# Windowed attention, MLP, Fourier mixing and a mixture-of-experts layer

A Trainium2 kernel in raw Bass, and a series of changes to it. Each change is traced through the code, then its result is given.

The kernel keeps 2048 tokens in `x` as sixteen tiles of 128 rows and runs four stages on them: attention with relative position terms, an MLP, a Fourier block and eight routed experts. Each engine has its own program with `Fori` loops, and every order between engines comes from hand-counted semaphores in `s`. TensorE transposes and multiplies into PSUM banks of `ps`, the vector and scalar engines empty those banks, the Pool makes lower-precision copies and fills `vp`, and the sync engine moves data through DRAM. Before each stage the vector engine takes `bn_stats` and `bn_aggr` per tile, and `inv_std` turns them into `rstd` together with the scalar engine. Attention runs six head pairs over two buffers `n`, with the maxima of pair `p + 1` prepared while pair `p` is multiplied.

## The inputs

The reference program's inputs, by name, type and shape:

~~~text
x: float32 [8, 16, 16, 192]
L0_conv_qkv_w: float32 [576, 192]
L0_conv_qkv_b: float32 [576]
L0_conv_proj_w: float32 [192, 192]
L0_conv_proj_b: float32 [192]
L0_conv_rel_pos_h: float32 [27, 16]
L0_conv_rel_pos_w: float32 [27, 16]
L0_ffn_in_weight: float32 [768, 192]
L0_ffn_in_bias: float32 [768]
L0_ffn_out_weight: float32 [768, 192]
L1_conv_w1: complex64 [4, 48, 48]
L1_conv_b1: complex64 [4, 48]
L1_conv_w2: complex64 [4, 48, 48]
L1_conv_b2: complex64 [4, 48]
L1_conv_Wb: float32 [192, 192]
L1_conv_bb: float32 [192]
L1_ffn_gate_w: float32 [8, 192]
L1_ffn_w1: float32 [8, 192, 768]
L1_ffn_b1: float32 [8, 768]
L1_ffn_w2: float32 [8, 768, 192]
L1_ffn_b2: float32 [8, 192]
~~~

## The kernel

This version passes the check below. Parts that the changes do not touch are left out, as marked.

~~~python
from contextlib import ExitStack
import concourse.bass as bass
from concourse import mybir
F32 = mybir.dt.float32
BF16 = mybir.dt.bfloat16
I32 = mybir.dt.int32
ALU = mybir.AluOpType
ACT = mybir.ActivationFunctionType
X = mybir.AxisListType.X
ds = bass.ds
P = 128
NIMG = 8
SIDE = 16
TOK = SIDE * SIDE
NTOK = NIMG * TOK
NT = NTOK // P
D = 192
C = 96
WS = 14
WIN = WS * WS
NH = 12
HD = 16
NPAIR = NH // 2
MAINC = WS * SIDE
EDGE = TOK - WIN
PAD0 = P
PAD1 = WIN - PAD0
KBLK = TOK + PAD1
KCOLS = PAD0 + NIMG * KBLK
HALF = 64
KROWS = HALF + 48
AUG = 48
HID = 768
HT = HID // P
FREQ = SIDE * (SIDE // 2 + 1)
FT = FREQ // 2
NE = 8
NTILE = 39
NSLOT = NTILE * P
BIG = -1.0e30
MAX_AT = [range(3 * j, min(3 * j + 3, 20)) for j in range(7)] + [range(0)] * 3
def metaformer(nc, a, out):
    with ExitStack() as ctx:
        def sb(name, shape, dt=F32, stack=ctx):
            return stack.enter_context(nc.sbuf_tensor(name, shape, dt))
        def sem(name):
            return ctx.enter_context(nc.semaphore(name))
        def dram(name, shape, dt=F32):
            return nc.dram_tensor(name, shape, dt, kind="Internal").ap()
        ps = ctx.enter_context(nc.psum_tensor("ps", [P, 8, 512], F32))
# ... lines 51 to 135 left out
        hs = sb("hs", [P, HID])
        hts = sb("hts", [P, HT, P])
        ys = sb("ys", [P, 2, D])
        yg = sb("yg", [P, 2, 4, D])
        names = ("x_in w1_in w2_in w3_in "
                 "stat_chain var_ok sd_ok rstd_ok ones_ok zero_ok "
                 "n1 t1 xt1_ok q1_ps k1_ps v1_ps q1_ok k1_ok v1_ok k1_out0 k1_out1 q1_out kp_out vset "
                 "rel_ps relh_ok relw_ok rel_out0 rel_out1 low_ok low_out0 low_out1 "
                 "const_in lb0 lb1 lf0 lf1 v_pair vones "
                 "m_ps m_red m_turned m_row_ok m_in t_ps t_exp pv o_ok o_out "
                 "l_ao0 l_ao1 ao_r ao_ok p_ps res n4 t4 xt4_ok h_ps h_ok f_ps "
                 "a_x a_xf a_p1 a_y1 a_p2 a_y2 a_out moe_in xz "
                 "gchain g_n g_t g_xt g_ps g_exp g_both g_rank g_slot g_tab sc "
                 "xs_in0 xs_in1 e_t e_xt e_h e_g e_ht e_hts e_y e_ys y_out0 y_out1 "
                 "gath0 gath1 gath2 gath3 fin fchain stored")
        s = {n: sem(n) for n in names.split()}
        block = ctx.enter_context(nc.Block())
        def rel_done(eng, r):
            eng.wait_ge(s[("relh_ok", "relw_ok")[r % 2]], (8, 5)[r % 2] * (r // 2 + 1))
        def rel_copies(eng, copy, r):
            kind = r % 2
            out_ = rels[:, kind, :].rearrange("p (b t) -> p b t", b=NIMG)
            for j in range(4):
                eng.wait_ge(s["rel_ps"], 4 * r + j + 1)
                bank = ps[0:84, 4 * kind + j, :]
                if kind == 0:
                    rows = bank.rearrange("p (r x) -> p r x", r=4)
                    n = NIMG * WS
                    copy(out_[:, :, 4 * WS * j:4 * WS * (j + 1)].rearrange("p b (r w) -> p r b w", r=4),
                         rows[:, :, 0:n].rearrange("p r (b w) -> p r b w", b=NIMG), "relh_ok")
                    copy(out_[:, :, MAINC + 8 * j:MAINC + 8 * (j + 1)].rearrange("p b (r w) -> p r b w", r=4),
                         rows[:, :, n:P].rearrange("p r (b w) -> p r b w", b=NIMG), "relh_ok")
                else:
                    cols = bank.rearrange("p (r b h) -> p r b h", r=4, b=NIMG)
                    full = out_[:, :, 0:MAINC].rearrange("p b (h w) -> p w b h", w=WS)
                    if j < 3:
                        copy(full[:, 4 * j:4 * j + 4], cols, "relw_ok")
                    else:
                        copy(full[:, 12:14], cols[:, 0:2], "relw_ok")
                        copy(out_[:, :, MAINC:].rearrange("p b (h w) -> p w b h", w=2), cols[:, 2:4], "relw_ok")
        def key_cols(b):
            return PAD0 + b * KBLK
        @block.sync
        def _(sp):
            for j in range(4):
                sp.dma_start(x[:, 4 * j:4 * j + 4, :], a["xp"].rearrange("t p d -> p t d")[:, 4 * j:4 * j + 4, :]
                             ).then_inc(s["x_in"], 16)
            for dst, name in ((ident, "ident"), (wqkv, "wqkv"), (relh, "relh"), (relw, "relw")):
                sp.dma_start(dst[:], a[name]).then_inc(s["w1_in"], 16)
            for n in range(2):
                for e in range(2):
# ... lines 187 to 193 left out
                    sp.dma_start(ka[48:64, n, e, :], a["zero48"][0:16]).then_inc(s["const_in"], 16)
                    sp.dma_start(kb[48:64, n, e, :], a["zero48_b"][0:16]).then_inc(s["const_in"], 16)
                sp.dma_start(qa[48:64, n, :], a["zero48"][0:16, 0:NTOK]).then_inc(s["const_in"], 16)
                sp.dma_start(qb[48:64, n, :], a["zero48_b"][0:16, 0:NTOK]).then_inc(s["const_in"], 16)
            with sp.Fori(0, NIMG // 2) as it:
                for u in range(2):
                    sp.wait_ge(s["k1_ok"], 2 * it + u + 1)
                    for gq in range(2):
                        sp.dma_start(k_d[0][gq * C:(gq + 1) * C, ds(PAD0 + KBLK * u + it * (2 * KBLK), KBLK)],
                                     kst[:, u, gq, :]).then_inc(s[f"k1_out{u}"], 16)
            sp.wait_ge(s["q1_ok"], NIMG)
            for gq in range(2):
                sp.dma_start(q_d[0][gq * C:(gq + 1) * C, :], qt[:, gq, :]).then_inc(s["q1_out"], 16)
            sp.wait_ge(s["k1_ok"], NIMG + 1)
            for gq in range(2):
                sp.dma_start(k_d[0][gq * C:(gq + 1) * C, 0:PAD0], kpad[:, gq, :]).then_inc(s["kp_out"], 16)
            for r in range(4):
                gq, kind = r // 2, r % 2
                rel_done(sp, r)
                sp.dma_start(rel_d[0][kind][gq * 84:(gq + 1) * 84, :], rels[:, kind, :]).then_inc(s[f"rel_out{kind}"], 16)
            def load_pair(p, n, low):
                Q, K = (qb, kb) if low else (qa, ka)
                for e in range(2):
                    r = e * HALF
                    sq = s[("lb" if low else "lf") + str(n)]
                    sp.dma_start(Q[r:r + HD, n, :], q_d[low][ds(HD * e + 2 * HD * p, HD), :]).then_inc(sq, 16)
                    for kind in range(2):
                        sp.dma_start(Q[r + HD + WS * kind:r + HD + WS * (kind + 1), n, :],
                                     rel_d[low][kind][ds(WS * e + 2 * WS * p, WS), :]).then_inc(sq, 16)
                    sp.dma_start(K[r:r + HD, n, e, :], k_d[low][ds(HD * e + 2 * HD * p, HD), :]).then_inc(sq, 16)
            def max_rows(p, n):
                sp.wait_ge(s["m_row_ok"], 2 * p + 2)
                for e in range(2):
                    r = e * HALF + AUG - 1
                    row = qa[r:r + 1, n, :].rearrange("o (b t) -> o b t", b=NIMG)
                    for q in range(2):
                        sp.dma_start(row[:, :, 98 * q:98 * q + 98],
                                     mrow[16 * e + 8 * q:16 * e + 8 * q + 8, n, :]).then_inc(s["m_in"], 16)
                    row = qa[r:r + 1, n, :].rearrange("o (bp t) -> o bp t", bp=NIMG // 2)
                    for par in range(2):
                        sp.dma_start(row[:, :, TOK * par + WIN:TOK * par + TOK],
                                     erow[4 * e:4 * e + 4, n, HALF * par + 4:HALF * par + 64]).then_inc(s["m_in"], 16)
            for k in range(2):
                sp.wait_ge(s[f"k1_out{k}"], 16 * 2 * (NIMG // 2))
            sp.wait_ge(s["q1_out"], 32)
            sp.wait_ge(s["kp_out"], 32)
            for k in range(2):
                sp.wait_ge(s[f"rel_out{k}"], 32)
                sp.wait_ge(s[f"low_out{k}"], 16 * 12)
            load_pair(0, 0, 1)
            load_pair(0, 0, 0)
# ... lines 245 to 247 left out
            def pair_step(p, n, more, rows=True):
# ... lines 249 to 251 left out
                if rows:
                    max_rows(p + 1, 1 - n)
                sp.wait_ge(s["o_ok"], 2 * p + 2)
                for par in range(2):
                    for e in range(2):
                        r = HALF * par + 32 * e
                        src = ot[r:r + 32, :, :].rearrange("p k t -> p (k t)").rearrange("p (bp t) -> p bp t", bp=4)
                        for d, q in ((o_d, 0), (sum_d, 1)):
                            dst = d[ds(HD * e + 2 * HD * p, HD), :].rearrange("p (bp t) -> p bp t", bp=4)
                            sp.dma_start(dst[:, :, TOK * par:TOK * par + TOK],
                                         src[16 * q:16 * q + 16]).then_inc(s["o_out"], 16)
                if more:
                    load_pair(p + 2, n, 0)
            with sp.Fori(0, NPAIR // 2 - 1) as it:
                for n in range(2):
                    pair_step(2 * it + n, n, True)
            pair_step(NPAIR - 2, 0, False)
            pair_step(NPAIR - 1, 1, False, False)
            sp.wait_ge(s["o_out"], 16 * 8 * NPAIR)
            for dst, name in ((wproj, "wproj"), (win, "win"), (wout, "wout"), (wb, "wb"), (dft, "dft"), (idft, "idft"),
                              (ab1, "ab1")):
# ... lines 273 to 293 left out
            sp.dma_start(b2e[:].rearrange("p e d -> p (e d)"), a["b2e"].broadcast_to([P, NE * D])).then_inc(s["w3_in"], 16)
            sp.wait_ge(s["res"], 3 * NT // 2)
            for dst, name in ((gate, "gate"), (tri, "tri"), (rev, "rev"), (step128, "step128"),
                              (scan0, "scan0"), (tab_f, "tab_f")):
# ... lines 298 to 304 left out
            with sp.Fori(0, (NTILE - 3) // 2) as it:
                for u in range(2):
                    sp.wait_ge(s["e_t"], 2 * it + u + 1)
                    sp.dma_start(xs[:, u, :], xs_d[ds((2 + u) * P + it * (2 * P), P), :]).then_inc(s[f"xs_in{u}"], 16)
                    sp.wait_ge(s["e_ys"], 2 * it + u + 1)
                    sp.dma_start(ys_d[ds(u * P + it * (2 * P), P), :], ys[:, u, :]).then_inc(s[f"y_out{u}"], 16)
            for j in range(NTILE - 3, NTILE):
                if j + 2 < NTILE:
                    sp.wait_ge(s["e_t"], j + 1)
                    sp.dma_start(xs[:, j % 2, :], xs_d[(j + 2) * P:(j + 3) * P, :]).then_inc(s[f"xs_in{j % 2}"], 16)
                sp.wait_ge(s["e_ys"], j + 1)
                sp.dma_start(ys_d[j * P:(j + 1) * P, :], ys[:, j % 2, :]).then_inc(s[f"y_out{j % 2}"], 16)
            for j in range(4):
# ... lines 318 to 322 left out
        def _(pool):
            done = [0]
            def alone(ins):
                ins.then_inc(s["zero_ok"], 1)
                done[0] += 1
                pool.wait_ge(s["zero_ok"], done[0])
            alone(nc.gpsimd.memset(xt1[:], 0.0))
            alone(nc.gpsimd.memset(pad_x[:], 0.0))
            alone(nc.gpsimd.memset(xt1[C:C + 1, :, :, :], 1.0))
            alone(nc.gpsimd.memset(pad_x[C:C + 1, :, :], 1.0))
            alone(nc.gpsimd.memset(vp[:, :, :, :, HD:], 1.0))
            def lower(n, src, dst, rows, cols):
                pool.wait_ge(s[f"low_out{n % 2}"], 16 * (n // 2))
                nc.gpsimd.tensor_copy(low[0:rows, n % 2, 0:cols], src).then_inc(s["low_ok"], 1)
                pool.wait_ge(s["low_ok"], n + 1)
                pool.dma_start(dst, low[0:rows, n % 2, 0:cols]).then_inc(s[f"low_out{n % 2}"], 16)
            for b in range(NIMG):
                pool.wait_ge(s["k1_ok"], b + 1)
                for gq in range(2):
                    lower(2 * b + gq, kst[:, b % 2, gq, :],
                          k_d[1][gq * C:(gq + 1) * C, PAD0 + KBLK * b:PAD0 + KBLK * (b + 1)], C, KBLK)
            n = 2 * NIMG
            pool.wait_ge(s["q1_ok"], NIMG)
            for gq in range(2):
                lower(n + gq, qt[:, gq, :], q_d[1][gq * C:(gq + 1) * C, :], C, NTOK)
            pool.wait_ge(s["k1_ok"], NIMG + 1)
            for gq in range(2):
                lower(n + 2 + gq, kpad[:, gq, :], k_d[1][gq * C:(gq + 1) * C, 0:PAD0], C, PAD0)
# ... lines 351 to 353 left out
            def values(p, nbuf):
                for lo, hi, rows in ((0, 2 * NIMG, 98), (2 * NIMG, 3 * NIMG + 1, P)):
                    nc.gpsimd.tensor_copy(
                        vp[0:rows, nbuf, lo:hi, :, 0:HD],
                        v_all[0:rows, lo:hi, ds(p * 32, 32)].rearrange("p k (e d) -> p k e d", e=2)
                    ).then_inc(s["v_pair"], 1)
                    pool.wait_ge(s["v_pair"], p * 2 + (1 if lo == 0 else 2))
            pool.wait_ge(s["v1_ok"], 2 * NIMG + 1)
            values(0, 0)
            values(1, 1)
            with pool.Fori(0, NPAIR // 2 - 1) as it:
                for nbuf in range(2):
                    pool.wait_ge(s["pv"], 20 * it + 10 * nbuf + 10)
                    values(2 * it + 2 + nbuf, nbuf)
            lates = [0]
            def late_op(ins):
                ins.then_inc(s["ones_ok"], 1)
                lates[0] += 1
                pool.wait_ge(s["ones_ok"], lates[0])
            pool.wait_ge(s["o_ok"], 2 * NPAIR)
            pool.wait_ge(s["o_out"], 16 * 8 * NPAIR)
            late_op(nc.gpsimd.memset(ao[C:C + 1, :, :, :], 1.0))
            late_op(nc.gpsimd.memset(xt[C:C + 1, :, :], 1.0))
            pool.wait_ge(s["w2_in"], 16 * 11)
            late_op(nc.gpsimd.tensor_scalar(aw1[:, :, 2, :], aw1[:, :, 1, :], -1.0, None, ALU.mult))
            late_op(nc.gpsimd.tensor_scalar(aw2[:, :, 1, 0, :], aw2[:, :, 0, 1, :], -1.0, None, ALU.mult))
            pool.wait_ge(s["res"], 3 * NT // 2)
            nc.gpsimd.memset(yg[:, 0, 0, :], 0.0).then_inc(s["xz"], 1)
            pool.wait_ge(s["xz"], 1)
            nc.gpsimd.memset(ones[:], 1.0).then_inc(s["xz"], 1)
            pool.wait_ge(s["xz"], 2)
            nc.gpsimd.memset(xst[C:C + 1, :, :], 1.0).then_inc(s["xz"], 1)
            pool.wait_ge(s["xz"], 3)
            pool.wait_ge(s["g_slot"], 2)
            pool.wait_ge(s["g_n"], NT)
            pool.wait_ge(s["moe_in"], 16 * (6 + NTILE))
            for t in range(NT):
                for k in range(2):
                    nc.gpsimd.indirect_dma_start(
                        xs_d[:, :], bass.IndirectOffsetOnAxis(ap=slot_i[:, k, t:t + 1], axis=0),
                        xnm[:, t, :], None).then_inc(s["sc"], 16)
            pool.wait_ge(s["y_out0"], 16 * ((NTILE + 1) // 2))
            pool.wait_ge(s["y_out1"], 16 * (NTILE // 2))
            for t in range(NT):
                if t >= 4:
                    pool.wait_ge(s["fin"], t - 3)
                for k in range(2):
                    nc.gpsimd.indirect_dma_start(
# ... lines 402 to 404 left out
        def _(act):
            def copy(dst, src, done):
                nc.scalar.activation(dst, src, ACT.Copy).then_inc(s[done], 1)
            def deviation(n):
                act.wait_ge(s["var_ok"], n)
                nc.scalar.activation(rstd[:], rstd[:], ACT.Sqrt).then_inc(s["sd_ok"], 1)
            act.wait_ge(s["zero_ok"], 4)
            deviation(1)
            with act.Fori(0, NIMG // 2) as it:
                for u in range(2):
                    act.wait_ge(s["t1"], 2 * it + u + 1)
                    copy(xt1[0:C, u, :, 0:TOK], ps[0:C, u, :].rearrange("p (c t) -> p c t", c=2), "xt1_ok")
                for u in range(2):
                    act.wait_ge(s["q1_ps"], 2 * it + u + 1)
                    copy(qt[:, :, ds(u * TOK + it * (2 * TOK), TOK)],
                         ps[0:C, 2, :].rearrange("p (g t) -> p g t", g=2), "q1_ok")
            for r in range(4):
                if r % 2 == 1:
                    if r >= 2:
                        act.wait_ge(s["rel_out1"], 16)
                        act.wait_ge(s["low_ok"], 2 * NIMG + 4 + r - 1)
                    rel_copies(act, copy, r)
            def exps(p, n, more):
                for tu in range(20):
                    j = tu // 2
                    if tu == 16 and more:
                        turn_max(p + 1, 1 - n)
                    act.wait_ge(s["t_ps"], 20 * p + tu + 1)
                    if tu < 4:
                        e, k = tu // 2, tu % 2
                        nc.scalar.activation(pte[:, e, k, :], ps[:, 2 + tu % 2, 0:NIMG * EDGE], ACT.Exp
                                             ).then_inc(s["t_exp"], 1)
                    else:
                        if tu % 2 == 0:
                            act.wait_ge(s["pv"], 10 * p + (j - 1 if j >= 4 else 0))
                        nc.scalar.activation(pt[:, (tu - 4) % 4, :], ps[0:98, 2 + tu % 2, 0:2 * WIN], ACT.Exp
                                             ).then_inc(s["t_exp"], 1)
            def turn_max(p, n):
                act.wait_ge(s["m_turned"], p + 1)
                nc.scalar.activation(mrow[:, n, :], ps[0:32, 4, 0:98], ACT.Copy).then_inc(s["m_row_ok"], 1)
                nc.scalar.activation(erow[:, n, :], ps[0:8, 4, P:2 * P], ACT.Copy).then_inc(s["m_row_ok"], 1)
# ... lines 446 to 448 left out
                    exps(2 * it + n, n, True)
            exps(NPAIR - 2, 0, True)
            exps(NPAIR - 1, 1, False)
            deviation(2)
            act.wait_ge(s["ones_ok"], 2)
            with act.Fori(0, NIMG // 2) as it:
                act.wait_ge(s["t4"], it + 1)
                for c in range(2):
                    copy(xt[0:C, c, :], ps[0:C, c, :], "xt4_ok")
                for m in range(HT):
                    act.wait_ge(s["h_ps"], it * HT + m + 1)
                    if m == 0:
                        act.wait_ge(s["f_ps"], it * 2)
                    nc.scalar.activation(ht[:, m, :], ps[:, 2 + m % 3, :], ACT.Gelu).then_inc(s["h_ok"], 1)
            deviation(3)
            with act.Fori(0, NIMG // 2) as it:
                act.wait_ge(s["t4"], 4 + it + 1)
                for c in range(2):
                    copy(xt[0:C, c, :], ps[0:C, c, :], "xt4_ok")
                for k in range(4):
                    act.wait_ge(s["a_x"], it * 4 + k + 1)
                    copy(xf[:, k % 2, k // 2, :, :].rearrange("p r f -> p (r f)"), ps[0:C, 2 + k, 0:2 * FREQ], "a_xf")
                for k in range(4):
                    act.wait_ge(s["a_p1"], it * 4 + k + 1)
                    nc.scalar.activation(y1[:, k // 2, k % 2, :, :].rearrange("p i f -> p (i f)"),
                                         ps[0:C, 2 + k, 0:2 * FREQ], ACT.Relu,
                                         bias=ab1[:, k // 2, k % 2:k % 2 + 1]).then_inc(s["a_y1"], 1)
            deviation(4)
            for j in range(4):
                act.wait_ge(s["g_t"], j + 1)
                for c in range(2):
                    copy(xtm[:, c, :], ps[0:C, c, :], "g_xt")
            act.wait_ge(s["gchain"], 3)
            nc.scalar.activation(g["exp"][:], g["sub"][:], ACT.Exp).then_inc(s["g_exp"], 1)
            def gelu(j):
                for h in range(2):
                    act.wait_ge(s["e_h"], 2 * j + h + 1)
                    nc.scalar.activation(hs[:, 384 * h:384 * h + 384], ps[:, 1 + h, 0:384], ACT.Gelu
                                         ).then_inc(s["e_g"], 1)
            def turned(j):
                act.wait_ge(s["e_t"], j + 1)
                copy(xst[0:C, :, :], ps[0:C, 0, 0:2 * P].rearrange("p (c t) -> p c t", c=2), "e_xt")
            act.wait_ge(s["xz"], 3)
            turned(0)
            gelu(0)
# ... lines 494 to 497 left out
                    turned(2 * it + u + 2)
            gelu(NTILE - 2)
            turned(NTILE - 1)
            gelu(NTILE - 1)
        @block.vector
        def _(dve):
            def stats(t):
                nc.vector.bn_stats(stat[:, ds(t, 1), :], x[:, ds(t, 1), :]).then_inc(s["stat_chain"], 1)
            mvf = mv[:].rearrange("p t k -> p (t k)")
            def normal(dst, t):
                return nc.vector.tensor_scalar(dst, x[:, ds(t, 1), :], mvf[:, ds(t * 2, 1)], rstd[:, ds(t, 1)],
                                               ALU.subtract, ALU.mult)
            def inv_std(n, eps):
                dve.wait_ge(s["stat_chain"], 2 * NT * n - NT)
                for t in range(NT):
                    nc.vector.bn_aggr(mv[:, t, :], stat[:, t, :]).then_inc(s["stat_chain"], 1)
                dve.wait_ge(s["stat_chain"], 2 * NT * n)
                nc.vector.tensor_scalar(rstd[:], mv[:, :, 1], eps, None, ALU.add).then_inc(s["var_ok"], 1)
                dve.wait_ge(s["sd_ok"], n)
                nc.vector.reciprocal(rstd[:], rstd[:]).then_inc(s["rstd_ok"], 1)
                dve.wait_ge(s["rstd_ok"], n)
            for t in range(NT):
                dve.wait_ge(s["x_in"], 64)
                stats(t)
            inv_std(1, 1e-6)
            with dve.Fori(0, NIMG // 2) as it:
                dve.wait_ge(s["t1"], it * 2)
                for k in range(4):
                    normal(xn1[:, k // 2, k % 2:k % 2 + 1, :], it * 4 + k).then_inc(s["n1"], 1)
                for u in range(2):
                    dve.wait_ge(s["k1_ps"], 2 * it + u + 1)
                    dve.wait_ge(s[f"k1_out{u}"], it * 32)
                    dve.wait_ge(s["low_ok"], it * 4)
                    nc.vector.tensor_scalar(kst[:, u, :, :], ps[0:C, 3:5, 0:KBLK], HD ** -0.5, None, ALU.mult
                                            ).then_inc(s["k1_ok"], 1)
                    dve.wait_ge(s["v1_ps"], it * 4 + 2 * u + 1)
                    nc.vector.tensor_copy(v_all[0:98, ds(it * 4 + 2 * u, 2), :],
                                          ps[0:98, 5, 0:2 * D].rearrange("p (k d) -> p k d", k=2)).then_inc(s["v1_ok"], 1)
                    dve.wait_ge(s["v1_ps"], it * 4 + 2 * u + 2)
                    nc.vector.tensor_copy(v_all[:, ds(it * 2 + 2 * NIMG + u, 1), :], ps[:, 6, 0:D]).then_inc(s["v1_ok"], 1)
            dve.wait_ge(s["k1_ps"], NIMG + 1)
            nc.vector.tensor_scalar(kpad[:], ps[0:C, 3, 0:2 * PAD0].rearrange("p (g t) -> p g t", g=2), HD ** -0.5, None,
                                    ALU.mult).then_inc(s["k1_ok"], 1)
            dve.wait_ge(s["v1_ps"], 2 * NIMG + 1)
            nc.vector.tensor_copy(v_all[:, 3 * NIMG, :], ps[:, 5, 0:D]).then_inc(s["v1_ok"], 1)
            def copy(dst, src, done):
                nc.vector.tensor_copy(dst, src).then_inc(s[done], 1)
            for r in range(4):
                if r % 2 == 0:
                    if r >= 2:
                        dve.wait_ge(s["rel_out0"], 16)
                        dve.wait_ge(s["low_ok"], 2 * NIMG + 4 + r - 1)
                    rel_copies(dve, copy, r)
            def maxima(p, n, mu):
                dve.wait_ge(s["m_ps"], 20 * p + mu + 1)
                if mu < 16:
                    e, b = mu % 2, mu // 2
                    dst = negm[0:98, n, 16 * e + b:16 * e + b + 9:8]
                    src = ps[0:98, mu % 2, 0:2 * WIN].rearrange("p (q k) -> p q k", q=2)
                else:
                    e, hb = (mu - 16) // 2, mu % 2
                    dst = nege[:, n, 4 * e + 2 * hb:4 * e + 2 * hb + 2]
                    src = ps[:, mu % 2, :].rearrange("p (q k) -> p q k", q=2)
                nc.vector.tensor_reduce(dst, src, X, ALU.max, negate=True).then_inc(s["m_red"], 1)
            def outputs(p, k):
                dve.wait_ge(s["pv"], 10 * p + (6, 10)[k])
                if k == 0:
                    dve.wait_ge(s["o_out"], 128 * p)
                nc.vector.tensor_copy(ot[:, k, :], ps[:, 5 + k, :]).then_inc(s["o_ok"], 1)
            def pair(p, n, more):
                for j in range(10):
                    if more:
                        for mu in MAX_AT[j]:
                            maxima(p + 1, 1 - n, mu)
                    if j == 7:
                        outputs(p, 0)
                outputs(p, 1)
# ... lines 575 to 581 left out
            with dve.Fori(0, NIMG // 2) as it:
                for u in range(2):
                    dve.wait_ge(s[f"l_ao{u}"], it * 64 + 64)
                    nc.vector.reciprocal(osum[:, u], osum[:, u]).then_inc(s["ao_r"], 1)
                    dve.wait_ge(s["ao_r"], 2 * it + u + 1)
                    nc.vector.tensor_tensor(ao[0:C, u], ao[0:C, u], osum[:, u], ALU.mult).then_inc(s["ao_ok"], 1)
                    dve.wait_ge(s["p_ps"], 2 * it + u + 1)
                    xi = x[:, ds(it * 4 + 2 * u, 2), :]
                    nc.vector.tensor_tensor(xi, xi, ps[:, u, 0:2 * D].rearrange("p (k d) -> p k d", k=2), ALU.add
                                            ).then_inc(s["res"], 1)
                    dve.wait_ge(s["res"], 2 * it + u + 1)
                    for k in range(2):
                        stats(it * 4 + 2 * u + k)
            def residual(first, base_res, it):
                for k in range(2):
                    dve.wait_ge(s[first[0]], it * 2 + k + 1)
                    xi = x[:, ds(it * 4 + 2 * k, 2), :]
                    nc.vector.tensor_tensor(xi, xi, ps[:, first[1] + k, 0:2 * D].rearrange("p (k d) -> p k d", k=2), ALU.add
                                            ).then_inc(s["res"], 1)
                    dve.wait_ge(s["res"], base_res + it * 2 + k + 1)
                    for q in range(2):
                        stats(it * 4 + 2 * k + q)
            inv_std(2, 1e-5)
            with dve.Fori(0, NIMG // 2) as it:
                dve.wait_ge(s["t4"], it)
                for k in range(4):
                    normal(xn[:, k:k + 1, :], it * 4 + k).then_inc(s["n4"], 1)
                residual(("f_ps", 6), NT // 2, it)
            inv_std(3, 1e-6)
            with dve.Fori(0, NIMG // 2) as it:
                dve.wait_ge(s["a_x"], it * 4)
                for k in range(4):
                    normal(xn[:, k:k + 1, :], it * 4 + k).then_inc(s["n4"], 1)
                dve.wait_ge(s["w2_in"], 16 * 11)
                for k in range(4):
                    dve.wait_ge(s["a_p2"], it * 4 + k + 1)
                    nc.vector.tensor_tensor(y2[:, k // 2, k % 2, :], ps[0:FT, 2 + k, 0:4 * C], ab2[:], ALU.add
                                            ).then_inc(s["a_y2"], 1)
                residual(("a_out", 6), NT, it)
            inv_std(4, 1e-5)
            dve.wait_ge(s["a_out"], NIMG)
            for t in range(NT):
                nc.vector.tensor_scalar(xnm[:, t, :], x[:, t, :], mv[:, t, 0:1], rstd[:, t:t + 1],
                                        ALU.subtract, ALU.mult).then_inc(s["g_n"], 1)
            chain = [0]
            def link(ins, wait=True):
                chain[0] += 1
                ins.then_inc(s["gchain"], 1)
                if wait:
                    dve.wait_ge(s["gchain"], chain[0])
            def per8(v):
                return v.unsqueeze(2).broadcast_to([P, NT, NE])
# ... lines 634 to 643 left out
            def pick(p_, m, k_, one):
                link(red(v16[m][:], g[p_][:], X, ALU.max))
                link(tt(g["eq"][:], g[p_][:], per8(v16[m][:]), ALU.is_equal))
                link(tt(g["t"][:], g["eq"][:], rev[:], ALU.mult))
                link(red(v16[k_][:], g["t"][:], X, ALU.max))
                link(tt(g[one][:], rev[:], per8(v16[k_][:]), ALU.is_equal))
# ... lines 650 to 686 left out
            def hidden(j):
                for h in range(2):
                    dve.wait_ge(s["e_ht"], 2 * j + h + 1)
                    nc.vector.tensor_copy(hts[:, 3 * h:3 * h + 3, :],
                                          ps[:, 3 + h, 0:3 * P].rearrange("p (k t) -> p k t", k=3)).then_inc(s["e_hts"], 1)
            def result(j, u, waits):
                e = dve.value_load(texp_i[0:1, ds(j, 1)], min_val=0, max_val=NE - 1)
                dve.wait_ge(s["e_y"], j + 1)
                dve.wait_ge(s[f"y_out{u}"], waits)
                nc.vector.tensor_tensor(ys[:, u, :], ps[:, 5, 0:D], b2e[:, ds(e, 1), :].rearrange("p o d -> p (o d)"),
                                        ALU.add).then_inc(s["e_ys"], 1)
            hidden(0)
            with dve.Fori(0, (NTILE - 3) // 2) as it:
# ... lines 700 to 714 left out
        def _(pe):
            mm = nc.tensor.matmul
            def two(dst, lhs, rhs):
                mm(dst, lhs(0)[0:C], rhs(0)[0:C], start=True, stop=False)
                return mm(dst, lhs(1), rhs(1), start=False, stop=True)
            pe.wait_ge(s["w1_in"], 64)
            pe.wait_ge(s["zero_ok"], 4)
            with pe.Fori(0, NIMG // 2) as it:
                for u in range(2):
                    pe.wait_ge(s["n1"], it * 4 + 2 * u + 2)
                    pe.wait_ge(s["xt1_ok"], it * 2)
                    for k in range(2):
                        for c in range(2):
                            last = nc.tensor.transpose(ps[0:C, u, c * TOK + k * P:c * TOK + (k + 1) * P],
                                                       xn1[:, u, k, c * C:(c + 1) * C], ident[:])
                    last.then_inc(s["t1"], 1)
                for u in range(2):
                    pe.wait_ge(s["xt1_ok"], 2 * it + u + 1)
                    pe.wait_ge(s["q1_ok"], 2 * it + u)
                    for gq in range(2):
                        last = two(ps[0:C, 2, gq * TOK:(gq + 1) * TOK], lambda c: wqkv[:, c, gq * C:(gq + 1) * C],
                                   lambda c: xt1[:, u, c, 0:TOK])
                    last.then_inc(s["q1_ps"], 1)
                    pe.wait_ge(s["k1_ok"], 2 * it + u)
                    for gq in range(2):
                        last = two(ps[0:C, 3 + gq, 0:KBLK], lambda c: wqkv[:, c, D + gq * C:D + (gq + 1) * C],
                                   lambda c: xt1[:, u, c, :])
                    last.then_inc(s["k1_ps"], 1)
                    pe.wait_ge(s["v1_ok"], it * 4 + 2 * u)
                    for k in range(2):
                        last = two(ps[0:98, 5, k * D:(k + 1) * D], lambda c: xt1[:, u, c, 98 * k:98 * k + 98],
                                   lambda c: wqkv[:, c, 2 * D:])
                    last.then_inc(s["v1_ps"], 1)
                    two(ps[:, 6, 0:D], lambda c: xt1[:, u, c, WIN:KBLK], lambda c: wqkv[:, c, 2 * D:]
                        ).then_inc(s["v1_ps"], 1)
            pe.wait_ge(s["k1_ok"], NIMG)
            for gq in range(2):
                last = two(ps[0:C, 3, gq * PAD0:(gq + 1) * PAD0], lambda c: wqkv[:, c, D + gq * C:D + (gq + 1) * C],
                           lambda c: pad_x[:, c, :])
            last.then_inc(s["k1_ps"], 1)
            pe.wait_ge(s["v1_ok"], 2 * NIMG)
            two(ps[:, 5, 0:D], lambda c: pad_x[:, c, :], lambda c: wqkv[:, c, 2 * D:]).then_inc(s["v1_ps"], 1)
            pe.wait_ge(s["q1_ok"], NIMG)
            pe.wait_ge(s["k1_ok"], NIMG + 1)
            pe.wait_ge(s["v1_ok"], 2 * NIMG + 1)
            for r in range(4):
                gq, kind = r // 2, r % 2
# ... lines 762 to 801 left out
            def max_turn(p, n):
                pe.wait_ge(s["m_red"], 20 * p + 20)
                pe.wait_ge(s["m_row_ok"], 2 * p)
                nc.tensor.transpose(ps[0:32, 4, 0:98], negm[0:98, n, :], ident[0:98, 0:98])
                nc.tensor.transpose(ps[0:8, 4, P:2 * P], nege[:, n, :], ident[:]).then_inc(s["m_turned"], 1)
            def score_unit(p, n, tu):
                if tu >= 2:
                    pe.wait_ge(s["t_exp"], 20 * p + tu - 1)
                else:
                    pe.wait_ge(s["t_exp"], 20 * p)
                bank = 2 + tu % 2
                if tu < 4:
# ... lines 814 to 829 left out
            def product(p, n, w):
                pe.wait_ge(s["t_exp"], 20 * p + 2 * w + 2)
                if w < 2:
                    e = w
# ... lines 834 to 844 left out
                else:
                    b = w - 2
                    k, q, par = b // 4, (b // 2) % 2, b % 2
                    for kt in range(2):
                        for e in range(2):
                            r = HALF * par + 32 * e
                            last = mm(ps[r:r + 32, 5 + k, q * TOK:q * TOK + WIN], vp[0:98, n, 2 * b + kt, e, :],
                                      pt[:, (2 * b + e) % 4, kt * WIN:(kt + 1) * WIN], start=(kt == 0), stop=(kt == 1))
                last.then_inc(s["pv"], 1)
            def pair(p, n, more, itp):
                pe.wait_ge(s[f"lf{n}"], itp * 128 + 128)
                pe.wait_ge(s["m_in"], 128 * p + 128)
                pe.wait_ge(s["v_pair"], 2 * p + 2)
                if more:
                    pe.wait_ge(s[f"lb{1 - n}"], (itp + n) * 128 + 128)
                for j in range(10):
# ... lines 861 to 867 left out
                    if j == 1:
                        pe.wait_ge(s["o_ok"], 2 * p)
                    if j >= 1:
                        product(p, n, j - 1)
# ... lines 872 to 895 left out
            def turn(it, base_n, src):
                pe.wait_ge(s["n4"], base_n + it * 4 + 4)
                for c in range(2):
                    for k in range(4):
                        last = nc.tensor.transpose(ps[0:C, c, k * P:(k + 1) * P], src[:, k, c * C:(c + 1) * C], ident[:])
                return last
# ... lines 902 to 981 left out
            def turn_x(j, u, loaded):
                pe.wait_ge(s[f"xs_in{u}"], loaded)
                pe.wait_ge(s["e_xt"], j)
                for c in range(2):
                    last = nc.tensor.transpose(ps[0:C, 0, c * P:(c + 1) * P], xs[:, u, c * C:(c + 1) * C], ident[:])
                last.then_inc(s["e_t"], 1)
            def first(j):
                e = pe.value_load(texp_i[0:1, ds(j, 1)], min_val=0, max_val=NE - 1)
                pe.wait_ge(s["e_xt"], j + 1)
                pe.wait_ge(s["e_g"], 2 * j)
                for h in range(2):
                    two(ps[:, 1 + h, 0:384], lambda c: xst[:, c, :],
                        lambda c: w1e[:, ds(e, 1), c, 384 * h:384 * h + 384]).then_inc(s["e_h"], 1)
            def turn_h(j):
                for h in range(2):
                    pe.wait_ge(s["e_g"], 2 * j + h + 1)
                    pe.wait_ge(s["e_hts"], 2 * j)
                    for k in range(3):
                        last = nc.tensor.transpose(ps[:, 3 + h, k * P:(k + 1) * P],
                                                   hs[:, (3 * h + k) * P:(3 * h + k + 1) * P], ident[:])
                    last.then_inc(s["e_ht"], 1)
            def second(j):
                e = pe.value_load(texp_i[0:1, ds(j, 1)], min_val=0, max_val=NE - 1)
                pe.wait_ge(s["e_hts"], 2 * j + 2)
                pe.wait_ge(s["e_ys"], j)
                for k in range(HT):
                    last = mm(ps[:, 5, 0:D], hts[:, k, :], w2e[:, ds(e, 1), k, :], start=(k == 0), stop=(k == HT - 1))
                last.then_inc(s["e_y"], 1)
# ... lines 1010 to 1035 left out
    def put(col, kh, kw, pens):
        kconst[kh, col] = 1
        kconst[WS + kw, col] = 1
        for i in range(3):
            kconst[2 * WS + i, col] = pens[i]
        kconst[31, col] = 1
# ... lines 1042 to 1081 left out
def window_order():
    import numpy as np
    grid = np.arange(TOK).reshape(SIDE, SIDE)
    return np.concatenate([grid[:, :WS].reshape(-1), grid[:, WS:].reshape(-1)])
def chunked(w, bias=None):
    import numpy as np
    n = w.shape[1]
    out = np.zeros((C + (bias is not None), 2, n), np.float32)
    out[:C] = w.reshape(2, C, n).transpose(1, 0, 2)
    if bias is not None:
        out[C, 1] = bias
    return out
def diagonal(blocks):
    import numpy as np
    n, r, c = blocks.shape
    out = np.zeros((n * r, n * c), blocks.dtype)
    for i in range(n):
        out[i * r:(i + 1) * r, i * c:(i + 1) * c] = blocks[i]
    return out
# ... lines 1101 to 1113 left out
    def parts(z):
        return z.view(np.float32).reshape(z.shape + (2,))
# ... lines 1116 to 1127 left out
def kernel(**inputs):
# ... lines 1129 to 1133 left out
    a = {k: nc.dram_tensor("in_" + k, z.shape, mybir.dt.from_np(z.dtype), kind="ExternalInput").ap()
         for k, z in arrays.items()}
    out = nc.dram_tensor("out", (NT, P, D), F32, kind="ExternalOutput").ap()
# ... lines 1137 to 1142 left out
~~~

## The check

Each version is built for the chip and then run in the instruction-level simulator with its race detector on. The run must end, and the outputs must be finite and agree with the reference within bounds. A version can fail by a data race (a PSUM bank conflict among them), a semaphore race, a deadlock, NaN or inf, wrong values, a read of memory that it has not written, or a refusal by the build. The simulator fills memory that was never written with NaN and refuses most reads of bytes that still belong to an earlier tile.

## Change 1, to the kernel above

~~~diff
--- before.py
+++ after.py
@@ -261,6 +261,7 @@
                             sp.dma_start(dst[:, :, TOK * par:TOK * par + TOK],
                                          src[16 * q:16 * q + 16]).then_inc(s["o_out"], 16)
                 if more:
+                    sp.wait_ge(s["pv"], 10 * p + 10)
                     load_pair(p + 2, n, 0)
             with sp.Fori(0, NPAIR // 2 - 1) as it:
                 for n in range(2):
@@ -336,11 +337,15 @@
                 nc.gpsimd.tensor_copy(low[0:rows, n % 2, 0:cols], src).then_inc(s["low_ok"], 1)
                 pool.wait_ge(s["low_ok"], n + 1)
                 pool.dma_start(dst, low[0:rows, n % 2, 0:cols]).then_inc(s[f"low_out{n % 2}"], 16)
-            for b in range(NIMG):
-                pool.wait_ge(s["k1_ok"], b + 1)
-                for gq in range(2):
-                    lower(2 * b + gq, kst[:, b % 2, gq, :],
-                          k_d[1][gq * C:(gq + 1) * C, PAD0 + KBLK * b:PAD0 + KBLK * (b + 1)], C, KBLK)
+            with pool.Fori(0, NIMG // 2) as it:
+                for u in range(2):
+                    pool.wait_ge(s["k1_ok"], 2 * it + u + 1)
+                    for gq in range(2):
+                        pool.wait_ge(s[f"low_out{gq}"], it * 32 + 16 * u)
+                        nc.gpsimd.tensor_copy(low[0:C, gq, 0:KBLK], kst[:, u, gq, :]).then_inc(s["low_ok"], 1)
+                        pool.wait_ge(s["low_ok"], it * 4 + 2 * u + gq + 1)
+                        pool.dma_start(k_d[1][gq * C:(gq + 1) * C, ds(PAD0 + KBLK * u + it * (2 * KBLK), KBLK)],
+                                       low[0:C, gq, 0:KBLK]).then_inc(s[f"low_out{gq}"], 16)
             n = 2 * NIMG
             pool.wait_ge(s["q1_ok"], NIMG)
             for gq in range(2):
@@ -501,16 +506,15 @@
             gelu(NTILE - 1)
         @block.vector
         def _(dve):
-            def stats(t):
+            def stats(t, base):
                 nc.vector.bn_stats(stat[:, ds(t, 1), :], x[:, ds(t, 1), :]).then_inc(s["stat_chain"], 1)
+                dve.wait_ge(s["stat_chain"], base + 1)
+                nc.vector.bn_aggr(mv[:, ds(t, 1), :], stat[:, ds(t, 1), :]).then_inc(s["stat_chain"], 1)
             mvf = mv[:].rearrange("p t k -> p (t k)")
             def normal(dst, t):
                 return nc.vector.tensor_scalar(dst, x[:, ds(t, 1), :], mvf[:, ds(t * 2, 1)], rstd[:, ds(t, 1)],
                                                ALU.subtract, ALU.mult)
             def inv_std(n, eps):
-                dve.wait_ge(s["stat_chain"], 2 * NT * n - NT)
-                for t in range(NT):
-                    nc.vector.bn_aggr(mv[:, t, :], stat[:, t, :]).then_inc(s["stat_chain"], 1)
                 dve.wait_ge(s["stat_chain"], 2 * NT * n)
                 nc.vector.tensor_scalar(rstd[:], mv[:, :, 1], eps, None, ALU.add).then_inc(s["var_ok"], 1)
                 dve.wait_ge(s["sd_ok"], n)
@@ -518,7 +522,7 @@
                 dve.wait_ge(s["rstd_ok"], n)
             for t in range(NT):
                 dve.wait_ge(s["x_in"], 64)
-                stats(t)
+                stats(t, 2 * t)
             inv_std(1, 1e-6)
             with dve.Fori(0, NIMG // 2) as it:
                 dve.wait_ge(s["t1"], it * 2)
@@ -591,8 +595,8 @@
                                             ).then_inc(s["res"], 1)
                     dve.wait_ge(s["res"], 2 * it + u + 1)
                     for k in range(2):
-                        stats(it * 4 + 2 * u + k)
-            def residual(first, base_res, it):
+                        stats(it * 4 + 2 * u + k, 2 * NT + it * 8 + 4 * u + 2 * k)
+            def residual(first, base_res, base_stat, it):
                 for k in range(2):
                     dve.wait_ge(s[first[0]], it * 2 + k + 1)
                     xi = x[:, ds(it * 4 + 2 * k, 2), :]
@@ -600,13 +604,13 @@
                                             ).then_inc(s["res"], 1)
                     dve.wait_ge(s["res"], base_res + it * 2 + k + 1)
                     for q in range(2):
-                        stats(it * 4 + 2 * k + q)
+                        stats(it * 4 + 2 * k + q, base_stat + it * 8 + 4 * k + 2 * q)
             inv_std(2, 1e-5)
             with dve.Fori(0, NIMG // 2) as it:
                 dve.wait_ge(s["t4"], it)
                 for k in range(4):
                     normal(xn[:, k:k + 1, :], it * 4 + k).then_inc(s["n4"], 1)
-                residual(("f_ps", 6), NT // 2, it)
+                residual(("f_ps", 6), NT // 2, 4 * NT, it)
             inv_std(3, 1e-6)
             with dve.Fori(0, NIMG // 2) as it:
                 dve.wait_ge(s["a_x"], it * 4)
@@ -617,7 +621,7 @@
                     dve.wait_ge(s["a_p2"], it * 4 + k + 1)
                     nc.vector.tensor_tensor(y2[:, k // 2, k % 2, :], ps[0:FT, 2 + k, 0:4 * C], ab2[:], ALU.add
                                             ).then_inc(s["a_y2"], 1)
-                residual(("a_out", 6), NT, it)
+                residual(("a_out", 6), NT, 6 * NT, it)
             inv_std(4, 1e-5)
             dve.wait_ge(s["a_out"], NIMG)
             for t in range(NT):
~~~

The change adds a `pv` wait before `load_pair(p + 2, n, 0)`, turns the Pool's unrolled lowering of `kst` into a `Fori` loop, and issues each tile's `bn_aggr` inside `stats`. Two things are to be checked: whether every `base` passed to `stats` equals the `stat_chain` count at that point, and whether the loop's `low_out` and `low_ok` thresholds protect each reuse of `low`.

`stats` now adds one to `stat_chain` for `bn_stats` and one for `bn_aggr`, so a pass over `NT` = 16 tiles adds 32. The callers start from 0, `2 * NT`, `4 * NT` and `6 * NT` and add twice the tile index: tile `it * 4 + 2 * u + k` gets `it * 8 + 4 * u + 2 * k`. So `base + 1` is every earlier increment plus this tile's `bn_stats`, and `2 * NT * n` in `inv_std` covers all sixteen `bn_aggr`. In `residual`, `mv` is overwritten behind that trip's four `normal` calls: the `f_ps` or `a_out` wait there opens only after TensorE has waited for `n4` to count all four.

Slot `low[0:C, gq, 0:KBLK]` is refilled once `low_out{gq}` reaches `it * 32 + 16 * u`, sixteen per earlier image, so every DMA that read it has landed. Four copies a trip bring `low_ok` to exactly `it * 4 + 2 * u + gq + 1` before each DMA reads. Eight images leave 128, which `lower(n + gq, ...)` expects as `16 * (n // 2)`.

The `pv` wait follows `o_ok` at `2 * p + 2`; `outputs(p, 1)` already waited for `pv` at `10 * p + 10`, so it opens at once.

Verdict: it passes the check.

Result: the version passed the check.

## Change 2, on top of change 1

~~~diff
--- before.py
+++ after.py
@@ -261,7 +261,6 @@
                             sp.dma_start(dst[:, :, TOK * par:TOK * par + TOK],
                                          src[16 * q:16 * q + 16]).then_inc(s["o_out"], 16)
                 if more:
-                    sp.wait_ge(s["pv"], 10 * p + 10)
                     load_pair(p + 2, n, 0)
             with sp.Fori(0, NPAIR // 2 - 1) as it:
                 for n in range(2):
~~~

The change removes the sync engine's wait for `pv` to reach `10 * p + 10` before `load_pair(p + 2, n, 0)`. Two things are to be checked: whether the earlier wait for `o_ok` at `2 * p + 2` implies that pair `p`'s last `product` is done, and whether every matmul reading `qa` and `ka` in buffer `n` is then ordered before the new loads.

`outputs` adds one to `o_ok` per call, `outputs(p, 0)` and then `outputs(p, 1)`, so `2 * p + 2` is reached when the second copy has finished. That copy waits for `pv` at `10 * p + (6, 10)[k]`, which is `10 * p + 10` for `k` = 1, and `product` adds one per `w`. The deleted wait therefore asked for a count already reached, and pair `p`'s tenth product is done.

`load_pair(p + 2, n, 0)` writes buffer `n` of `qa` and `ka`, which `score_unit(p, n, tu)` reads. The product with `w` = 9 waits for `t_exp` at `20 * p + 20`, and `exps` raises each of those twenty counts after `t_ps` at `20 * p + tu + 1`. All twenty score units thus end before the last product starts. Any other matmul issued ahead of it is also done, since the Trainium skill's page "TensorE: Matmul & The Clock Gate" has matmuls complete in program order. Pair `p + 1` takes buffer `1 - n`, and pair `p + 2` first waits on `lf{n}`, 128 counts for the eight DMAs of each load.

Verdict: it passes the check.

Result: the version passed the check.

## Change 3, to the kernel above

~~~diff
--- before.py
+++ after.py
@@ -149,6 +149,8 @@
                  "xs_in0 xs_in1 e_t e_xt e_h e_g e_ht e_hts e_y e_ys y_out0 y_out1 "
                  "gath0 gath1 gath2 gath3 fin fchain stored")
         s = {n: sem(n) for n in names.split()}
+        from_one = ("xt1_ok q1_ok k1_ok v1_ok t1 k1_out0 k1_out1 low_ok o_ok t_exp pv o_out res t4 f_ps "
+                    "a_x a_y2 a_out y_out0 y_out1 e_ys").split()
         block = ctx.enter_context(nc.Block())
         def rel_done(eng, r):
             eng.wait_ge(s[("relh_ok", "relw_ok")[r % 2]], (8, 5)[r % 2] * (r // 2 + 1))
@@ -177,6 +179,8 @@
             return PAD0 + b * KBLK
         @block.sync
         def _(sp):
+            for name in from_one:
+                sp.sem_inc(s[name], 1)
             for j in range(4):
                 sp.dma_start(x[:, 4 * j:4 * j + 4, :], a["xp"].rearrange("t p d -> p t d")[:, 4 * j:4 * j + 4, :]
                              ).then_inc(s["x_in"], 16)
@@ -197,14 +201,14 @@
                 sp.dma_start(qb[48:64, n, :], a["zero48_b"][0:16, 0:NTOK]).then_inc(s["const_in"], 16)
             with sp.Fori(0, NIMG // 2) as it:
                 for u in range(2):
-                    sp.wait_ge(s["k1_ok"], 2 * it + u + 1)
+                    sp.wait_ge(s["k1_ok"], 1 + 2 * it + u + 1)
                     for gq in range(2):
                         sp.dma_start(k_d[0][gq * C:(gq + 1) * C, ds(PAD0 + KBLK * u + it * (2 * KBLK), KBLK)],
                                      kst[:, u, gq, :]).then_inc(s[f"k1_out{u}"], 16)
-            sp.wait_ge(s["q1_ok"], NIMG)
+            sp.wait_ge(s["q1_ok"], 1 + NIMG)
             for gq in range(2):
                 sp.dma_start(q_d[0][gq * C:(gq + 1) * C, :], qt[:, gq, :]).then_inc(s["q1_out"], 16)
-            sp.wait_ge(s["k1_ok"], NIMG + 1)
+            sp.wait_ge(s["k1_ok"], 1 + NIMG + 1)
             for gq in range(2):
                 sp.dma_start(k_d[0][gq * C:(gq + 1) * C, 0:PAD0], kpad[:, gq, :]).then_inc(s["kp_out"], 16)
             for r in range(4):
@@ -234,7 +238,7 @@
                         sp.dma_start(row[:, :, TOK * par + WIN:TOK * par + TOK],
                                      erow[4 * e:4 * e + 4, n, HALF * par + 4:HALF * par + 64]).then_inc(s["m_in"], 16)
             for k in range(2):
-                sp.wait_ge(s[f"k1_out{k}"], 16 * 2 * (NIMG // 2))
+                sp.wait_ge(s[f"k1_out{k}"], 1 + 16 * 2 * (NIMG // 2))
             sp.wait_ge(s["q1_out"], 32)
             sp.wait_ge(s["kp_out"], 32)
             for k in range(2):
~~~

The change has the sync engine add one to each semaphore in `from_one` at its start, and raises its waits on `k1_ok`, `q1_ok`, `k1_out0` and `k1_out1` by one. Two things are to be checked: whether every wait on a `from_one` semaphore, on every engine, allows for the extra one, and whether `sem_inc` may share these semaphores with their engine and DMA increments.

`sp.sem_inc(s[name], 1)` puts `k1_ok` at 1 as the run starts. The sync engine's waits on it are raised, but the Pool keeps `pool.wait_ge(s["k1_ok"], b + 1)`, which asks for 1 at `b` = 0. After its five `alone` memsets the Pool passes it, `low_out0` is asked for 0, and `lower` copies `kst[:, 0, 0, :]`. The vector engine's first write of `kst` stands behind the `x_in` loads, `inv_std(1)`, the `normal` calls, the transposes and `k1_ps`. No line holds the Pool for that chain, so it reads bytes that nothing has written. The scalar engine's `t1` wait has the same fault, but stands behind `deviation(1)` and `var_ok`, which the Pool does not need.

`k1_out0`, `k1_out1`, `o_out`, `y_out0` and `y_out1` count DMAs. The Trainium skill's page "DMA: Bandwidth & Descriptors" wants such a semaphore at 0 on first DMA use, and each now starts at 1. The first DMA on `k1_out0` waits for `k1_ok` at 2, hence for the vector write, so the Pool's read is met first.

Verdict: it reads memory that it has not written, or goes out of bounds.

Result: the version read memory that it had not written, or went out of bounds.

~~~text
RuntimeError: Attempt to read data for sbuf tensor kst (id: 26) accessed memory that's uninitialized
~~~

## Change 4, to the kernel above

~~~diff
--- before.py
+++ after.py
@@ -412,7 +412,7 @@
             deviation(1)
             with act.Fori(0, NIMG // 2) as it:
                 for u in range(2):
-                    act.wait_ge(s["t1"], 2 * it + u + 1)
+                    act.wait_ge(s["t1"], 1 + 2 * it + u + 1)
                     copy(xt1[0:C, u, :, 0:TOK], ps[0:C, u, :].rearrange("p (c t) -> p c t", c=2), "xt1_ok")
                 for u in range(2):
                     act.wait_ge(s["q1_ps"], 2 * it + u + 1)
@@ -422,7 +422,7 @@
                 if r % 2 == 1:
                     if r >= 2:
                         act.wait_ge(s["rel_out1"], 16)
-                        act.wait_ge(s["low_ok"], 2 * NIMG + 4 + r - 1)
+                        act.wait_ge(s["low_ok"], 1 + 2 * NIMG + 4 + r - 1)
                     rel_copies(act, copy, r)
             def exps(p, n, more):
                 for tu in range(20):
@@ -436,7 +436,7 @@
                                              ).then_inc(s["t_exp"], 1)
                     else:
                         if tu % 2 == 0:
-                            act.wait_ge(s["pv"], 10 * p + (j - 1 if j >= 4 else 0))
+                            act.wait_ge(s["pv"], 1 + 10 * p + (j - 1 if j >= 4 else 0))
                         nc.scalar.activation(pt[:, (tu - 4) % 4, :], ps[0:98, 2 + tu % 2, 0:2 * WIN], ACT.Exp
                                              ).then_inc(s["t_exp"], 1)
             def turn_max(p, n):
@@ -452,13 +452,13 @@
             deviation(2)
             act.wait_ge(s["ones_ok"], 2)
             with act.Fori(0, NIMG // 2) as it:
-                act.wait_ge(s["t4"], it + 1)
+                act.wait_ge(s["t4"], 1 + it + 1)
                 for c in range(2):
                     copy(xt[0:C, c, :], ps[0:C, c, :], "xt4_ok")
                 for m in range(HT):
                     act.wait_ge(s["h_ps"], it * HT + m + 1)
                     if m == 0:
-                        act.wait_ge(s["f_ps"], it * 2)
+                        act.wait_ge(s["f_ps"], 1 + it * 2)
                     nc.scalar.activation(ht[:, m, :], ps[:, 2 + m % 3, :], ACT.Gelu).then_inc(s["h_ok"], 1)
             deviation(3)
             with act.Fori(0, NIMG // 2) as it:
~~~

The change raises by one the scalar engine's waits on `t1`, `low_ok`, `pv` and `f_ps` and its first wait on `t4`, and adds no increment. Two things are to be checked: whether `t1` can reach `1 + 2 * it + u + 1` without the copy into `xt1` that the wait precedes, and whether `t4` can reach `1 + it + 1` without the copies into `xt` that follow.

On trip `it` = 0 TensorE transposes for `u` = 0 and `u` = 1 and adds one to `t1` each time; both need `xt1_ok` at `it * 2` = 0. So `t1` stands at 2. The scalar engine's wait for `u` = 0 asks for 2 and passes, and its copy brings `xt1_ok` to 1. For `u` = 1 the wait asks for 3. TensorE meanwhile passes `pe.wait_ge(s["xt1_ok"], 2 * it + u + 1)` for `u` = 0, issues that image's matmuls, and at `u` = 1 asks for `xt1_ok` = 2.

The third `t1` increment is a transpose of trip 1, behind that TensorE wait. The second `xt1_ok` increment is the copy of `u` = 1, behind the scalar engine's wait for `t1` = 3. Each engine holds what the other needs, and neither moves again.

The `t4` wait, now `1 + it + 1`, precedes the copies into `xt` after the attention and `deviation(2)`. It follows the blocked `t1` wait in the same scalar program, as do the raised `low_ok`, `pv` and `f_ps` waits, so none of them is issued and `t1` is met first.

Verdict: it deadlocks.

Result: the version deadlocked.

~~~text
DeadlockException: Deadlock detected!
simulate(): machine quiescent with 6 timeline(s) still parked — deadlock:
  Core 0: ACT waits for PE, PE waits for ACT.
  The program has branches, so an instruction said to be still to come may never run.
  Core 0: ACT is stuck at I-1084 (Activation, kernel.py:407): t1 (Sem111) is 2 and must be >= 3. PE I-2892 (Matmult, kernel.py:728) adds 1 on each pass of its loop, and PE is stuck in that loop at I-2924; 1 more instruction would add to it.
  Core 0: PE is stuck at I-2924 (EventSemaphore, just before kernel.py:718): xt1_ok (Sem112) is 1 and must be >= 2. ACT I-1080 (Activation, kernel.py:407) adds 1 on each pass of its loop, and ACT is stuck in that loop at I-1084; 1 more instruction would add to it.
[cut]
~~~
